# A change to a kernel

A Trainium2 kernel in raw Bass. Each change is traced through the code before it is run; then its result is given, and at the end why.

## The inputs

From the reference program:

~~~python
kernel_name = 'mk_adaln_ffn_d1_seqx_r8_534d3f'
~~~

The reference program's inputs, by name, type and shape:

~~~text
x: float32 [128, 32, 512]
cond_512: float32 [128, 64]
L0_cond_weights: float32 [4, 32, 32, 3]
L0_cond_biases: float32 [4, 32]
L0_cond_mod_w: float32 [4, 32, 64]
L0_cond_mod_b: float32 [4, 32]
L0_ffn_gate_w: float32 [16, 512]
L0_ffn_bias: float32 [16]
L0_ffn_Wg: float32 [16, 256, 512]
L0_ffn_Wu: float32 [16, 256, 512]
L0_ffn_Wd: float32 [16, 512, 256]
L0_ffn_Sg: float32 [256, 512]
L0_ffn_Su: float32 [256, 512]
L0_ffn_Sd: float32 [512, 256]
~~~

## The kernel

This version passes the check below. Parts that the changes do not touch are left out, as marked.

~~~python
from contextlib import ExitStack
import concourse.bass as bass
from concourse import mybir
P = 128
F32 = mybir.dt.float32
F32R = mybir.dt.float32r
BF16 = mybir.dt.bfloat16
I32 = mybir.dt.int32
U32 = mybir.dt.uint32
ALU = mybir.AluOpType
ACT = mybir.ActivationFunctionType
AX_X = mybir.AxisListType.X
def mk_adaln_ffn(nc, x, style, cw, cb, mod_w, mod_b, gate_w, ebias, Wg, Wu, Wd, Sg, Su, Sd, out):
    B, C, L = x.shape
    NL, _, _, K = cw.shape
    SD = style.shape[1]
    E, I, H = Wg.shape
    TOPK = 4
    T = B * C
    G = T // P
    NB = P // C
    HC = H // P
    IC = I // P
    JOB = 2 * P
    MAXJOBS = T // JOB
    assert 2 * MAXJOBS == T // P
    COLS = T // P
    PAD = 2 * P
    TAPS = (3, 6, 3, 6)
    TAP0 = (0, 3, 9, 12)
    NT = sum(TAPS)
    UP, SAME, DOWN, SQ = K, K + 1, K + 3, K + 7
    NM = K + 7
    Q = P // C
    W = 2 * L // Q
    SCALE = 1.0 / float(C * K * K) ** 0.5
    assert L == 512 and H == L and C * NB == P and 2 * I == 512 and NL == 4 and K == 3
    JOBS = TOPK * T // JOB + E
    WBANK = (2, 3, 6, 7, 0, 1)
    SHARED_WBANK = (2, 3, 6, 7, 4, 5)
    BK = (1 / 8, 3 / 8, 3 / 8, 1 / 8)
    UPK = tuple(2 * b for b in BK)
    x_rows = x.rearrange("b c l -> (b c) l")
    h_rows = nc.dram_tensor("h_rows", [T + PAD, H], F32, kind="Internal").ap()
    lists = nc.dram_tensor("lists", [P * E * COLS, 2], F32, kind="Internal").ap()
    with ExitStack() as ctx:
        def sb(name, shape, dt=F32):
            return ctx.enter_context(nc.sbuf_tensor(name, shape, dt))
        def sem(name):
            return ctx.enter_context(nc.semaphore(name))
        bank = [ctx.enter_context(nc.psum_tensor(f"bank{i}", [P, 512], F32)) for i in range(8)]
# ... lines 52 to 87 left out
        wraw = sb("wraw", [P, 2 * IC, H])
        wdraw = sb("wdraw", [P, HC, I])
# ... lines 90 to 128 left out
        cnt = sb("cnt", [P, E])
        over = sb("over", [P, E, E])
        njobs = sb("njobs", [P, E])
        before = sb("before", [P, E + 1, E])
# ... lines 133 to 141 left out
        table = sb("table", [P, E + 1, 5], I32)
# ... lines 143 to 162 left out
        S = {n: sem(n) for n in names}
        LANDS = {nc.gpsimd.engine: "pool", nc.scalar.engine: "act", nc.vector.engine: "dve", nc.tensor.engine: "pe"}
        def land(eng):
            eng.sem_inc(S[f"landed_{LANDS[eng.engine]}"], 1)
        def products(pe, hi, lo, hi_wait=None, lo_wait=None):
            for passes, wait in ((hi, hi_wait), (lo, lo_wait)):
                if wait is not None:
                    pe.wait_ge(*wait)
                for dst, a, b, start, stop in passes:
                    r = pe.matmul(dst, a, b, start=start, stop=stop)
            return r
        def in_passes(dst, fixed, data, fixed_first, first, last):
            order = (lambda f, x: (f, x)) if fixed_first else (lambda f, x: (x, f))
            hi = [(dst,) + order(f[a], x[0]) for f, x in zip(fixed, data) for a in range(2)]
            lo = [(dst,) + order(f[0], x[1]) for f, x in zip(fixed, data)]
            hi = [p + (first and n == 0, False) for n, p in enumerate(hi)]
            lo = [p + (False, last and n == len(lo) - 1) for n, p in enumerate(lo)]
            return hi, lo
        def in_lists(value, least, most):
            return nc.s_assert_within(value, least, most, skip_runtime_bounds_check_because=
                                      "an expert has at most MAXJOBS jobs, so its columns are its own in the lists")
        def routed(eng, expert):
            eng.wait_ge(S["table_ready"], 1)
            turns = eng.value_load(meta[0:1, 0:1], min_val=1, max_val=E // 2)
            experts = eng.value_load(meta[0:1, 1:2], min_val=1, max_val=E)
            with eng.Fori(0, turns) as p:
                for u in range(2):
                    i = p * 2 + u
                    def one():
                        first = eng.value_load(table[0:1, bass.ds(i, 1), 2], min_val=0, max_val=JOBS)
                        end = eng.value_load(table[0:1, bass.ds(i, 1), 3], min_val=1, max_val=JOBS)
                        expert(i, first, end, 1 - u)
                    if u == 0:
                        one()
                    else:
                        with eng.If(i < experts):
                            one()
        MATRICES = ((0, 0, K), (1, SAME, 2), (2, DOWN, 4), (None, UP, 1))
        def wbank(n, c):
            return bank[(SHARED_WBANK if isinstance(n, int) and n == 0 else WBANK)[c]]
        def matrices(eng, blocks, copy):
            for q in blocks:
                rows = slice(C * q, C * q + C)
                copy(big[rows, 0:K, q, :], mats[rows, 0:K])
                copy(big[rows, SQ:SQ + 4, q, :], mats[rows, NT:NT + 4])
                lo, hi = max(0, 2 * q - 4), min(Q, 2 * q + 2)
                copy(big[rows, UP, lo:hi, :], mats[rows, TAP0[1] + 4 - 2 * q + lo:TAP0[1] + 4 - 2 * q + hi])
                for at, many, l, back in ((SAME, 2, 2, q), (DOWN, 4, 3, 2 * q + 1)):
                    for m in range(many):
                        lo, hi = max(0, back - Q * m), min(Q, back - Q * m + TAPS[l])
                        if lo < hi:
                            tap = TAP0[l] + Q * m - back
                            r = copy(big[rows, at + m, lo:hi, :], mats[rows, tap + lo:tap + hi])
            return r
        def of_matrices(src, at, m):
            return big[:, at:at + m].rearrange("p t q c -> p (t q c)") if src is None else bank[src][:, 0:m * P]
        block = ctx.enter_context(nc.Block())
        @block.sync
        def _(sp):
# ... lines 222 to 227 left out
            sp.dma_start(gnat[:], gate_w).then_inc(S["gate_loaded"], 16)
            sp.dma_start(wraw[:, 0:IC, :], Sg.rearrange("(m p) h -> p m h", p=P)).then_inc(S["raw_loaded"], 16)
            sp.dma_start(wraw[:, IC:, :], Su.rearrange("(m p) h -> p m h", p=P)).then_inc(S["raw_loaded"], 16)
            sp.dma_start(wdraw[:], Sd.rearrange("(m p) i -> p m i", p=P)).then_inc(S["raw_loaded"], 16)
            sp.dma_start(xraw[:, 1, :], x_rows[P:2 * P, :]).then_inc(S["x_loaded1"], 16)
            for g in range(2):
# ... lines 234 to 238 left out
            def stack(g):
                sp.wait_ge(S["x1_ready"], g * 2 + 2)
                if not (isinstance(g, int) and g == 0):
                    sp.wait_ge(S["l1_done"], g * 2)
                for q, (plane, src, dst) in enumerate(((1, 0, 1), (0, 0, 0), (1, 0, 0), (0, 1, 0))):
                    n = W - src - dst
                    for b in range(NB):
                        sp.dma_start(x1[C * q:C * q + C, :, b, dst:dst + n].bitcast(F32),
                                     x1p[C * b:C * b + C, :, plane, src:src + n].bitcast(F32)).then_inc(S["x1_stacked"], 16)
            stack(0)
            def body(g, par, k, head=False, tail=0):
                if tail < 2:
                    if tail < 1:
                        sp.wait_ge(S["x0_hi"], g + 1)
                        sp.wait_ge(S["x0_lo"], g + 1)
                        sp.dma_start(xraw[:, par, :], x_rows[bass.ds(P * (g + 2), P), :]).then_inc(S[f"x_loaded{par}"], 16)
                    if tail < 1 or g < G - 1:
                        stack(g + 1)
                if not head:
                    sp.wait_ge(S["o_ready"], g)
                    sp.dma_start(out[bass.ds(P * (g - 1), P), :], orow[:, 1 - par, :]).then_inc(S[f"o_written{1 - par}"], 16)
                    if tail < 1:
                        sp.dma_start(xbase[:, 1 - par, :], x_rows[bass.ds(P * (g + 1), P), :]).then_inc(S[f"base_loaded{1 - par}"], 16)
                if tail < 2:
                    sp.wait_ge(S["h_ready"], g + 1)
                    for q in range(Q):
                        sp.dma_start(h_rows[bass.ds(P * g, P), q * (L // Q):(q + 1) * (L // Q)].rearrange("(b c) w -> c b w", b=NB),
                                     hrow[C * q:C * q + C, par]).then_inc(S[f"h_written{par}"], 16)
            body(0, 0, 0, head=True)
            body(1, 1, None)
            body(2, 0, None)
            with sp.Fori(1, (G - 4) // 2) as it:
                for u in range(2):
                    body(it * 2 + (1 + u), (1 + u) % 2, None)
            body(G - 3, 1, None)
            body(G - 2, 0, None, tail=1)
            sp.dma_start(xbase[:, 1, :], x_rows[P * (G - 1):P * G, :]).then_inc(S["base_loaded1"], 16)
            body(G - 1, 1, None, tail=1)
            body(G, 0, None, tail=2)
            sp.wait_ge(S["scattered0"], 16 * TOPK * (G // 2))
            sp.wait_ge(S["scattered1"], 16 * TOPK * (G // 2))
            sp.dma_start(all_lists[:], lists.rearrange("(p n) w -> p n w", p=P)).then_inc(S["lists_loaded"], 16)
            def load_expert(i):
                number = sp.value_load(table[0:1, bass.ds(i, 1), 0], min_val=0, max_val=E - 1)
                sp.dma_start(wraw[:, 0:IC, :], Wg[bass.ds(number, 1)].rearrange("a (m p) h -> p (a m) h", p=P)).then_inc(S["raw_loaded"], 16)
                sp.dma_start(wraw[:, IC:, :], Wu[bass.ds(number, 1)].rearrange("a (m p) h -> p (a m) h", p=P)).then_inc(S["raw_loaded"], 16)
                sp.dma_start(wdraw[:], Wd[bass.ds(number, 1)].rearrange("a (m p) i -> p (a m) i", p=P)).then_inc(S["raw_loaded"], 16)
            sp.wait_ge(S["w_t"], HC + IC)
            sp.wait_ge(S["table_ready"], 1)
            load_expert(0)
            experts = sp.value_load(meta[0:1, 1:2], min_val=1, max_val=E)
            with sp.Fori(0, experts) as i:
                sp.wait_ge(S["w_t"], (i + 2) * (HC + IC))
                load_expert(i + 1)
            sp.wait_ge(S["raw_loaded"], (experts + 2) * 48)
            sp.sem_inc(S["landed_sp"], 1)
        @block.gpsimd
        def _(pool):
            pool.iota(iota_ei[:], pattern=[[1, E]], base=0, channel_multiplier=0).then_inc(S["iota_done"], 1)
            pool.iota(iota_b[:], pattern=[[1, E + 1]], base=0, channel_multiplier=0).then_inc(S["iota_done"], 1)
            pool.iota(tok_i[:], pattern=[[0, 1]], base=0, channel_multiplier=1).then_inc(S["iota_done"], 1)
            pool.iota(pad_i[:], pattern=[[P, 2]], base=T, channel_multiplier=1).then_inc(S["iota_done"], 1)
            pool.memset(ident[:], 0.0).then_inc(S["iota_done"], 1)
# ... lines 302 to 310 left out
            for n in range(PAD // P):
                pool.dma_start(out[T + P * n:T + P * n + P, :], zrow[:]).then_inc(S[f"b_added{n}"], 16)
            def scatter(g, par):
                pool.wait_ge(S["place_ready"], g + 1)
                land(pool)
                for k in range(TOPK):
                    pool.indirect_dma_start(
                        out=lists, out_offset=bass.IndirectOffsetOnAxis(ap=place[:, par, k:k + 1], axis=0),
                        in_=entry[:, par, k, :], in_offset=None).then_inc(S[f"scattered{par}"], 16)
            with pool.Fori(0, G // 2) as it:
                for u in range(2):
# ... lines 322 to 326 left out
            def column(i):
                return pool.value_load(table[0:1, bass.ds(i, 1), 1], min_val=0, max_val=(E - 1) * COLS)
            def gather(u):
                pool.indirect_dma_start(out=xg[:, u, :], out_offset=None, in_=h_rows,
                                        in_offset=bass.IndirectOffsetOnAxis(ap=gid[:, u, :], axis=0)).then_inc(S[f"b_gathered{u}"], 16)
            start = column(0)
            for u in range(2):
                pool.tensor_copy(gid[:, u, :], all_ids[:, bass.ds(start + u, 1)]).then_inc(S["gather_id"], 1)
            pool.wait_ge(S["gather_id"], 2)
            for u in range(2):
# ... lines 337 to 339 left out
            def add(u):
                pool.indirect_dma_start(out=out, out_offset=bass.IndirectOffsetOnAxis(ap=sid[:, u, :], axis=0),
                                        in_=yb[:, u, :], in_offset=None, compute_op=ALU.add).then_inc(S[f"b_added{u}"], 16)
            def add_second(j):
                pool.wait_ge(S["scatter_id"], j * 3 + 1)
                land(pool)
                pool.tensor_copy(sid[:, 1, :], sid_next[:]).then_inc(S["scatter_id"], 1)
                pool.wait_ge(S["scatter_id"], j * 3 + 2)
                pool.wait_ge(S["b_y"], j * 2 + 2)
                land(pool)
                add(1)
            def job(j, here, ahead):
                for u in range(2):
                    pool.wait_ge(S[f"b_gathered{u}"], 16 * (j + 1))
                    land(pool)
                    pool.tensor_copy(gid[:, u, :], all_ids[:, bass.ds(ahead + u, 1)]).then_inc(S["gather_id"], 1)
                for u in range(2):
                    pool.wait_ge(S["gather_id"], j * 2 + (3 + u))
                    pool.wait_ge(S["b_xt_t"], j * 2 + (1 + u))
                    land(pool)
                    gather(u)
                add_second(j)
                pool.tensor_copy(sid_next[:], all_ids[:, bass.ds(here + 1, 1)]).then_inc(S["scatter_id"], 1)
                pool.wait_ge(S["b_added0"], 16 * (j + 1))
                land(pool)
                pool.tensor_copy(sid[:, 0, :], all_ids[:, bass.ds(here, 1)]).then_inc(S["scatter_id"], 1)
                pool.wait_ge(S["b_added1"], 16 * (j + 2))
                pool.wait_ge(S["scatter_id"], j * 3 + 4)
                pool.wait_ge(S["b_y"], j * 2 + 3)
                land(pool)
                add(0)
# ... lines 371 to 388 left out
        def _(act):
            def weights_hi(n, b, c):
                dst = wup[b][0][:, c, :] if c < HC else wdn[b][0][:, c - HC, :]
                act.wait_ge(S["w_t"], n * (HC + IC) + (c + 1))
                act.activation(dst, wbank(n, c)[:], ACT.Copy).then_inc(S["w_hi"], 1)
            for q in range(Q):
# ... lines 395 to 399 left out
            for n, (src, at, m) in enumerate(MATRICES):
                act.wait_ge(S["diag_t"], n + 1) if src is not None else act.wait_ge(S["mats_ready"], 2)
                act.activation(cwt[0][:, at:at + m, :].rearrange("p t m -> p (t m)"), of_matrices(src, at, m),
                               ACT.Copy).then_inc(S["wts_hi"], 1)
            def first_in(g, par, k):
                act.wait_ge(S[f"x_loaded{par}"], 16 * (k + 1))
                land(act)
                act.activation(x0[0][:, 1:L + 1], xraw[:, par, :], ACT.Copy, scale=own[:, 0, bass.ds(g, 1)]).then_inc(S["x0_hi"], 1)
            def evac(g, samples, src, dst, l, done):
                for n, b in enumerate(samples):
                    r = act.activation(dst[:, n], src[:, n], ACT.Identity, scale=cA[:, l, bass.ds(g * NB + b, 1)],
                                       bias=cB[:, l, bass.ds(g * NB + b, 1)])
                r.then_inc(done, 1)
            def layer0(g):
                act.wait_ge(S["l0_done"], g + 1)
                if not (isinstance(g, int) and g == 0):
                    act.wait_ge(S["x1_ready"], g * 2)
                land(act)
                act.activation(t1[:], bank[0][:].rearrange("p (w two) -> p two w", two=2), ACT.Identity,
                               scale=own[:, 1, bass.ds(g, 1)], bias=own[:, 2, bass.ds(g, 1)]).then_inc(S["t1_ready"], 1)
            def body(g, par, k, tail=0):
                early = isinstance(g, int)
                stage = not (early and g == 0)
                if tail < 1:
                    layer0(g + 1)
                if stage:
                    act.wait_ge(S["xt_t"], g)
                    act.activation(xt[0][:, 0].rearrange("p q (b c) -> p q b c", b=NB),
                                   bank[5][:].rearrange("p (b q c) -> p q b c", b=NB, q=Q), ACT.Copy).then_inc(S["xt_hi"], 1)
                if tail < 2:
                    for ph in range(2):
                        act.wait_ge(S["l1_done"], g * 2 + (ph + 1))
                        if stage:
                            act.wait_ge(S["x2_ready"], g * 4 - 2 + 2 * ph)
                        land(act)
                        evac(g, (2 * ph, 2 * ph + 1), bank[1 + ph][:].rearrange("p (b w) -> p b w", b=2),
                             t2[:, 2 * ph:2 * ph + 2, :], 1, S["t2_ready"])
                if stage:
                    act.wait_ge(S["up_done"], g)
                    if not (early and g == 1):
                        act.wait_ge(S["z_ready"], g - 1)
                    act.activation(sg[:, 0, :], bank[6][:, 0:I], ACT.Sigmoid).then_inc(S["sg_ready"], 1)
                if tail < 1 and not (early and g == G - 2):
                    act.wait_ge(S["l0_done"], g + 2)
                    first_in(g + 2, par, k[0] + 1)
                for ph in range(2):
                    if ph == 1 and stage:
                        act.wait_ge(S["zt_t"], g)
                        act.activation(zt[0][:, 0].rearrange("p c t -> p (c t)"), bank[7][:, 0:I], ACT.Copy).then_inc(S["zt_hi"], 1)
                    if tail < 2:
                        act.wait_ge(S["l2_done"], g * 2 + (ph + 1))
                        if stage:
                            act.wait_ge(S["x3_ready"], g * 4 - 2 + 2 * ph)
                        land(act)
                        evac(g, (2 * ph, 2 * ph + 1), bank[3 + ph][:].rearrange("p (b w) -> p b w", b=2),
                             t3[:, 2 * ph:2 * ph + 2, 1:W + 1], 2, S["t3_ready"])
                if stage:
                    act.wait_ge(S["logit_ready"], g)
                    if not (early and g == 1):
                        act.wait_ge(S["mask_ready"], g - 1)
                    act.activation(sig[:], logit[:], ACT.Sigmoid).then_inc(S["sig_ready"], 1)
                if tail < 2:
                    act.wait_ge(S["l3_done"], g + 1)
                    if not (early and g < 2):
                        act.wait_ge(S[f"h_written{par}"], k[0] * (16 * Q))
                        act.wait_ge(S["xt_t"], g - 1)
                    land(act)
                    evac(g, range(NB), bank[1][:].rearrange("p (b w) -> p b w", b=NB), hrow[:, par], 3, S["h_ready"])
# ... lines 468 to 475 left out
            layer0(0)
            first_in(1, 1, 0)
            for c in range(HC + IC):
                weights_hi(0, 0, c)
            for g in range(3):
                body(g, g % 2, (g // 2, (g + 1) // 2))
            with act.Fori(0, (G - 6) // 2) as it:
                body(it * 2 + 3, 1, (it + 1, it + 2))
                body(it * 2 + 4, 0, (it + 2, it + 2))
            for g in range(G - 3, G + 1):
                body(g, g % 2, (g // 2, (g + 1) // 2), tail=max(0, g - G + 2))
            def turned_in(j, u):
                act.wait_ge(S["b_xt_t"], j * 2 + (u + 1))
                act.activation(xt[0][:, u].rearrange("p c t -> p (c t)"), bank[4 + u][:], ACT.Copy).then_inc(S["b_xt_hi"], 1)
            for c in range(HC + IC):
                weights_hi(1, 1, c)
            for u in range(2):
                turned_in(0, u)
            def job(j, ahead, b):
                def w(*chunks):
                    for c in chunks if ahead is not None else ():
                        weights_hi(ahead, 1 - b, c)
                def gate(u):
                    act.wait_ge(S["b_up"], j * 2 + (u + 1))
                    act.activation(sg[:, u, :], bank[u][:, 0:I], ACT.Sigmoid).then_inc(S["b_sg"], 1)
                def z_in(u):
                    act.wait_ge(S["b_zt_t"], j * 2 + (u + 1))
                    act.activation(zt[0][:, u].rearrange("p c t -> p (c t)"), bank[2 + u][:, 0:I], ACT.Copy).then_inc(S["b_zt_hi"], 1)
                w(0, 1)
                gate(0)
                w(2, 3)
                z_in(0)
                gate(1)
                turned_in(j + 1, 0)
                w(4)
                z_in(1)
                turned_in(j + 1, 1)
                w(5)
            def expert(i, first, end, b):
                job(first, i + 2, b)
                with act.If(first + 1 < end):
                    with act.Fori(first + 1, end) as j:
                        job(j, None, b)
                land(act)
            routed(act, expert)
        @block.vector
        def _(dve):
            count = [0]
            def link(ins):
                ins.then_inc(S["dve_step"], 1)
                count[0] += 1
                dve.wait_ge(S["dve_step"], count[0])
# ... lines 528 to 550 left out
            def owns(n, a):
                for b in range(NB):
                    rows = slice(C * b, C * b + C)
                    r = dve.tensor_copy(own[rows, n, :], a[rows, 0, :].rearrange("p (g b) -> p g b", b=NB)[:, :, b])
                return r
# ... lines 556 to 591 left out
            for n, (src, at, m) in enumerate(MATRICES):
                dve.wait_ge(S["wts_hi"], n + 1)
                dve.tensor_tensor(cwt[1][:, at:at + m, :].rearrange("p t m -> p (t m)"), of_matrices(src, at, m),
                                  cwt[0][:, at:at + m, :].rearrange("p t m -> p (t m)").bitcast(F32), ALU.subtract).then_inc(S["wts_lo"], 1)
            def first_in(g, par, k):
                dve.wait_ge(S["x0_hi"], g + 1)
                dve.scalar_tensor_tensor(out=x0[1][:, 1:L + 1], in0=xraw[:, par, :], scalar=own[:, 0, bass.ds(g, 1)],
                                         in1=x0[0][:, 1:L + 1].bitcast(F32), op0=ALU.mult, op1=ALU.subtract).then_inc(S["x0_lo"], 1)
# ... lines 600 to 615 left out
            dve.tensor_tensor(gwt[:, :, 1, :], bank[6][:, 0:HC * E].rearrange("p (c e) -> p c e", c=HC),
                              gwt[:, :, 0, :].bitcast(F32), ALU.subtract).then_inc(S["wts_lo"], 1)
            def weights_lo(n, b, c):
                dst = wup[b][1][:, c, :] if c < HC else wdn[b][1][:, c - HC, :]
                hi = wup[b][0][:, c, :] if c < HC else wdn[b][0][:, c - HC, :]
                dve.wait_ge(S["w_hi"], n * (HC + IC) + (c + 1))
                dve.tensor_tensor(dst, wbank(n, c)[:], hi.bitcast(F32), ALU.subtract).then_inc(S["w_lo"], 1)
            base = [count[0], 0, None]
            def step(ins):
                base[1] += 1
                ins.then_inc(S["dve_step"], 1)
                dve.wait_ge(S["dve_step"], base[0] + base[1] if base[2] is None else base[2] + base[1])
            def split(hi, lo, src, ready):
                ins = dve.tensor_copy(hi, src)
                ins.then_inc(ready, 1)
                return lambda n: (dve.wait_ge(ready, n), dve.tensor_tensor(lo, src, hi.bitcast(F32), ALU.subtract).then_inc(ready, 1))
            def layer0(g):
                dve.wait_ge(S["t1_ready"], g + 1)
                if not (isinstance(g, int) and g == 0):
                    dve.wait_ge(S["x1_stacked"], g * (16 * Q * NB))
                split(x1p[:, 0], x1p[:, 1], t1[:], S["x1_ready"])(g * 2 + 1)
            def body(g, par, k, tail=0):
                early = isinstance(g, int)
                stage = tail < 3 and not (early and g == 0)
                if tail < 1:
                    first_in(g + 1, 1 - par, None)
                if not (early and g < 2):
                    dve.wait_ge(S["prefix_done"], g - 1)
                    dve.tensor_tensor(cum[:, 1 - par, :], cum[:, par, :], mask[:], ALU.add)
                    step(dve.tensor_tensor(pos[:], bank[7][:, 0:E], region[:], ALU.add))
                    step(dve.tensor_tensor(hotpos[:], hot[:], pos[:].rearrange("p (a e) -> p a e", a=1).broadcast_to([P, TOPK, E]), ALU.mult))
                    step(dve.reduce_sum(key[:], hotpos[:], AX_X))
                    step(dve.tensor_copy(key_i[:], key[:]))
                    dve.tensor_scalar(lane_i[:], key_i[:], P - 1, 9, ALU.bitwise_and, ALU.logical_shift_left)
                    step(dve.tensor_scalar(col_i[:], key_i[:], 7, None, ALU.logical_shift_right))
                    land(dve)
                    dve.tensor_tensor(place[:, par, :], lane_i[:], col_i[:], ALU.add).then_inc(S["place_ready"], 1)
                if tail < 1:
                    layer0(g + 1)
                if stage:
                    dve.wait_ge(S["xt_hi"], g)
                    turned = lambda a: a[:, 0].rearrange("p q (b c) -> p q b c", b=NB)
# ... lines 658 to 686 left out
                if stage:
                    dve.wait_ge(S["logits_done"], g)
                    step(dve.tensor_copy(lpart[:], bank[0][:, E:2 * E]))
                    dve.tensor_tensor(logit[:], bank[0][:, 0:E], lpart[:], ALU.add).then_inc(S["logit_ready"], 1)
                    dve.wait_ge(S["sig_ready"], g)
                    step(dve.tensor_tensor(sc[:], sig[:], biasrow[:], ALU.add))
# ... lines 693 to 699 left out
                    step(dve.tensor_tensor(hot[:], iota_e[:].rearrange("p (a e) -> p a e", a=1).broadcast_to([P, TOPK, E]),
                                           topf[:].rearrange("p (k a) -> p k a", a=1).broadcast_to([P, TOPK, E]), ALU.is_equal))
                    with nc.allow_low_precision(reason="zeros and ones"):
                        dve.reduce_sum(mask[:], hot[:].rearrange("p k e -> p e k"), AX_X).then_inc(S["mask_ready"], 1)
                    if not (early and g < 3):
                        dve.wait_ge(S[f"scattered{1 - par}"], k * (16 * TOPK))
                    dve.tensor_scalar(entry[:, 1 - par, :, 1], top[:, 0:TOPK], trec[:], None, ALU.mult)
                    step(dve.tensor_copy(entry[:, 1 - par, :, 0], tok[:].broadcast_to([P, TOPK])))
                    dve.tensor_scalar(tok[:], tok[:], float(P), None, ALU.add)
                    dve.wait_ge(S["down_done"], g)
                    dve.wait_ge(S[f"base_loaded{1 - par}"], (k + 1) * 16)
                    if not (early and g < 3):
                        dve.wait_ge(S[f"o_written{1 - par}"], k * 16)
                    dve.tensor_tensor(orow[:, 1 - par, :], xbase[:, 1 - par, :], bank[5][:], ALU.add).then_inc(S["o_ready"], 1)
            assert P * E * COLS == P << 9 and COLS * P == T and P == 1 << 7
            layer0(0)
            for c in range(HC + IC):
                weights_lo(0, 0, c)
            for g in range(3):
                body(g, g % 2, (g - 1) // 2)
            start, base[1] = base[0] + base[1], 0
            per_group = 19
            with dve.Fori(0, (G - 6) // 2) as it:
                base[2] = it * (2 * per_group) + start
                body(it * 2 + 3, 1, it + 1)
                assert base[1] == per_group, base[1]
                body(it * 2 + 4, 0, it + 1)
            base[:] = [start + (G - 6) * per_group, 0, None]
            for g in range(G - 3, G + 2):
                body(g, g % 2, (g - 1) // 2, tail=max(0, g - G + 2))
            count[0] = base[0] + base[1]
            dve.wait_ge(S["count_done"], 1)
            wide = lambda a: a.rearrange("p (i a) -> p i a", a=1).broadcast_to([P, a.shape[1], E])
            rows = lambda a: a.rearrange("p (a e) -> p a e", a=1).broadcast_to([P, E + 1, E])
            link(dve.tensor_copy(cnt[:], bank[7][:, 0:E]))
            link(dve.tensor_tensor(over[:], wide(cnt[:]), thresh[:].rearrange("p (a m) -> p a m", a=1).broadcast_to([P, E, E]), ALU.is_gt))
            some = over[:, :, 0]
            dve.tensor_tensor(spread[:, 1], before[:], rows(some), ALU.mult)
            link(dve.reduce_sum(njobs[:], over[:], AX_X))
            dve.reduce_sum(rank[:], spread[:, 1], AX_X)
            link(dve.tensor_tensor(spread[:, 0], before[:], rows(njobs[:]), ALU.mult))
            dve.reduce_sum(job0[:], spread[:, 0], AX_X)
            link(dve.tensor_tensor(found[:], wide(iota_bf[:]), rows(rank[:, 0:E]), ALU.is_equal))
            dve.tensor_scalar(beyond[:], iota_bf[:], rank[:, E:E + 1], job0[:, E:E + 1], ALU.is_ge, ALU.mult)
            dve.tensor_scalar(ahalf[:], iota_e[:, 0:E // 2], 2.0, rank[:, E:E + 1], ALU.mult, ALU.is_lt)
            link(dve.tensor_tensor(found[:], found[:], rows(some), ALU.mult))
            dve.reduce_sum(pairs[:], ahalf[:], AX_X)
            dve.tensor_tensor(spread[:, 2], found[:], rows(iota_e[:]), ALU.mult)
            link(dve.tensor_tensor(spread[:, 3], found[:], rows(job0[:, 0:E]), ALU.mult))
            dve.reduce_sum(order[:], spread[:, 2], AX_X)
            link(dve.reduce_sum(first[:], spread[:, 3], AX_X))
            dve.tensor_copy(meta[:, 0:1], pairs[:])
            dve.tensor_copy(meta[:, 1:2], rank[:, E:E + 1])
            dve.tensor_copy(meta[:, 2:3], job0[:, E:E + 1])
            dve.tensor_copy(table[:, :, 0], order[:])
            dve.tensor_scalar(table[:, :, 1], order[:], float(COLS), None, ALU.mult)
            link(dve.tensor_tensor(first[:], first[:], beyond[:], ALU.add))
            dve.tensor_copy(table[:, :, 2], first[:])
            dve.tensor_scalar(table[:, 0:E, 4], first[:, 1:E + 1], 1.0, None, ALU.subtract)
            dve.tensor_copy(table[:, 0:E, 3], first[:, 1:E + 1]).then_inc(S["table_ready"], 1)
            dve.wait_ge(S["lists_loaded"], 16)
            dve.tensor_copy(all_ids[:], all_lists[:, :, 0]).then_inc(S["ids_ready"], 1)
            def turned_in(j, u):
                dve.wait_ge(S["b_xt_hi"], j * 2 + (u + 1))
                dve.tensor_tensor(xt[1][:, u].rearrange("p c t -> p (c t)"), bank[4 + u][:],
                                  xt[0][:, u].rearrange("p c t -> p (c t)").bitcast(F32), ALU.subtract).then_inc(S["b_xt_lo"], 1)
            dve.memset(tsum[:], 0.0).then_inc(S["b_zt_lo"], 2)
            dve.memset(yb[:, 1, :], 0.0).then_inc(S["b_y"], 2)
            for c in range(HC + IC):
                weights_lo(1, 1, c)
            for u in range(2):
                turned_in(0, u)
            def job(j, ahead, b, at):
                def w(*chunks):
                    for c in chunks if ahead is not None else ():
                        weights_lo(ahead, 1 - b, c)
                def glu(u):
                    dve.wait_ge(S["b_sg"], j * 2 + (u + 1))
                    dve.tensor_tensor(z[:, u, :], sg[:, u, :], bank[u][:, 0:I], ALU.mult).then_inc(S["dve_step"], 1)
                    dve.wait_ge(S["dve_step"], j * 2 + (count[0] + u + 1))
                    dve.tensor_tensor(z[:, u, :], z[:, u, :], bank[u][:, I:2 * I], ALU.mult).then_inc(S["b_z"], 1)
                def z_in(u):
                    dve.wait_ge(S["b_zt_hi"], j * 2 + (u + 1))
                    dve.tensor_tensor(zt[1][:, u].rearrange("p c t -> p (c t)"), bank[2 + u][:, 0:I],
                                      zt[0][:, u].rearrange("p c t -> p (c t)").bitcast(F32), ALU.subtract).then_inc(S["b_zt_lo"], 1)
                def weighted(u):
                    dve.wait_ge(S["b_down"], j * 2 + (u + 1))
                    dve.wait_ge(S[f"b_added{u}"], 16 * (j + 1 + u))
                    dve.tensor_scalar(yb[:, u, :], bank[6 + u][:], all_lists[:, bass.ds(at + u, 1), 1], None,
                                      ALU.mult).then_inc(S["b_y"], 1)
                w(0, 1)
                glu(0)
                w(2, 3)
                z_in(0)
                glu(1)
                turned_in(j + 1, 0)
                w(4)
                z_in(1)
                weighted(0)
                turned_in(j + 1, 1)
                w(5)
                weighted(1)
            def expert(i, first, end, b):
                at = dve.value_load(table[0:1, bass.ds(i, 1), 1], min_val=0, max_val=(E - 1) * COLS)
                job(first, i + 2, b, at)
                with dve.If(first + 1 < end):
                    with dve.Fori(first + 1, end) as j:
                        job(j, None, b, in_lists((j - first) * 2 + at, 0, E * COLS - 2))
                land(dve)
            routed(dve, expert)
        @block.tensor
        def _(pe):
# ... lines 812 to 831 left out
            r.then_inc(S["dem_psum"], 1)
            def turn_weights(n, c):
                if c == 0:
                    pe.wait_ge(S["raw_loaded"], n * 48 + 48)
                for m in range(2 * IC if c < HC else HC):
                    src = wraw[:, m, c:H:HC] if c < HC else wdraw[:, m, P * (c - HC):P * (c - HC) + P]
                    r = pe.transpose(wbank(n, c)[:, P * m:P * m + P], src, ident[:])
                r.then_inc(S["w_t"], 1)
            def expert_passes(u, x, w, chunks, dst):
                return in_passes(dst, [[w[a][:, c, :] for a in range(2)] for c in range(chunks)],
                                 [[x[a][:, u, c, :] for a in range(2)] for c in range(chunks)], False, True, True)
            def up(u, b, dst):
                return expert_passes(u, xt, wup[b], HC, dst)
            def down(u, b, dst):
                return expert_passes(u, zt, wdn[b], IC, dst)
            def turn_z(u, dst):
                for c in range(IC):
                    r = pe.transpose(dst[:, P * c:P * c + P], z[:, u, P * c:P * c + P], ident[:])
                return r
            def layer0(g):
                if isinstance(g, int) and g == 0:
                    pe.wait_ge(S["wts_lo"], len(MATRICES))
                else:
                    pe.wait_ge(S["t1_ready"], g)
                products(pe, *taps(bank[0][:], [(k, x0, k) for k in range(K)]),
                         (S["x0_hi"], g + 1), (S["x0_lo"], g + 1)).then_inc(S["l0_done"], 1)
            def taps(dst, terms):
                return in_passes(dst, [[cwt[a][:, t, :] for a in range(2)] for t, _, _ in terms],
                                 [[planes[a][:, at:at + L] for a in range(2)] for _, planes, at in terms], True, True, True)
            def columns(dst, terms):
                return in_passes(dst, [[cwt[a][0:n, m, :] for a in range(2)] for m, n, _ in terms],
                                 [[data(a) for a in range(2)] for _, _, data in terms], True, True, True)
            def body(g, par, tail=0):
                early = isinstance(g, int)
                stage = tail < 3 and not (early and g == 0)
                if not (early and g < 2):
                    pe.wait_ge(S["mask_ready"], g - 1)
                    pe.wait_ge(S["zt_lo"], g - 1)
                    pe.matmul(bank[7][:, 0:E], tri[:], mask[:], start=True, stop=False)
                    pe.matmul(bank[7][:, 0:E], ones[:], cum[:, par, :], start=False, stop=True).then_inc(S["prefix_done"], 1)
                if tail < 1:
                    if not (early and g < 2):
                        pe.wait_ge(S["logit_ready"], g - 1)
                    layer0(g + 1)
                if stage:
                    pe.wait_ge(S["h_ready"], g)
                    if not (early and g == 1):
                        pe.wait_ge(S["o_ready"], g - 1)
                    for c in range(HC):
                        r = pe.transpose(bank[5][:, P * c:P * c + P], hrow[:, 1 - par, c, :], ident[:])
                    r.then_inc(S["xt_t"], 1)
                if tail < 2:
                    if stage:
                        pe.wait_ge(S["h_ready"], g)
                        pe.wait_ge(S["t2_ready"], g * 2)
                    for ph in range(2):
                        both = slice(2 * ph, 2 * ph + 2)
                        products(pe, *columns(bank[1 + ph][:].rearrange("p (b w) -> p b w", b=2),
                                              [(UP, P, lambda a: x1[:, a, both, :])]),
                                 (S["x1_stacked"], (g + 1) * (16 * Q * NB))).then_inc(S["l1_done"], 1)
                if stage:
                    if not (early and g == 1):
                        pe.wait_ge(S["z_ready"], g - 1)
                    products(pe, *up(0, 0, bank[6][:]), (S["xt_hi"], g), (S["xt_lo"], g)).then_inc(S["up_done"], 1)
                if tail < 2:
                    if stage:
                        pe.wait_ge(S["t3_ready"], g * 2)
                    for ph in range(2):
# ... lines 900 to 912 left out
                if stage:
                    if tail < 1:
                        pe.wait_ge(S["t1_ready"], g + 2)
                    elif not (early and g == 1):
                        pe.wait_ge(S["logit_ready"], g - 1)
                    for c in range(HC):
                        if c == HC - 1:
# ... lines 920 to 933 left out
            pe.wait_ge(S["sqrt_done"], 1)
            for c in range(HC + IC):
                turn_weights(0, c)
            for g in range(3):
                body(g, g % 2)
            with pe.Fori(0, (G - 6) // 2) as it:
                body(it * 2 + 3, 1)
                body(it * 2 + 4, 0)
            body(G - 3, 1)
            body(G - 2, 0)
            body(G - 1, 1, tail=1)
            body(G, 0, tail=2)
            body(G + 1, 1, tail=3)
            pe.wait_ge(S["place_ready"], G)
            pe.matmul(bank[7][:, 0:E], ones[:], cum[:, G % 2, :], start=True, stop=True).then_inc(S["count_done"], 1)
            def turn_in(j, u):
                pe.wait_ge(S[f"b_gathered{u}"], 16 * (j + 1))
                if isinstance(j, int):
                    pe.wait_ge(S["o_ready"], G)
                else:
                    pe.wait_ge(S["b_xt_lo"], j * 2 + (u - 1))
                for c in range(HC):
                    r = pe.transpose(bank[4 + u][:, P * c:P * c + P], xg[:, u, P * c:P * c + P], ident[:])
                r.then_inc(S["b_xt_t"], 1)
            for c in range(HC + IC):
                turn_weights(1, c)
            for u in range(2):
                turn_in(0, u)
            pe.wait_ge(S["w_lo"], 2 * (HC + IC))
            def job(j, ahead, b):
                def w(*chunks):
                    for c in chunks if ahead is not None else ():
                        turn_weights(ahead, c)
                def w_taken(n):
                    if ahead is not None:
                        pe.wait_ge(S["w_lo"], ahead * (HC + IC) + n)
                pe.wait_ge(S["b_zt_lo"], j * 2 + 2)
                w(0, 1)
                products(pe, *up(0, b, bank[0][:]), (S["b_xt_hi"], j * 2 + 1), (S["b_xt_lo"], j * 2 + 1)).then_inc(S["b_up"], 1)
                pe.wait_ge(S["b_y"], j * 2 + 2)
                w(2, 3)
                of_hi, of_lo = up(1, b, bank[1][:])
                products(pe, of_hi, [], (S["b_xt_hi"], j * 2 + 2))
                w_taken(1)
                pe.wait_ge(S["b_z"], j * 2 + 1)
                turn_z(0, bank[2]).then_inc(S["b_zt_t"], 1)
                products(pe, [], of_lo, None, (S["b_xt_lo"], j * 2 + 2)).then_inc(S["b_up"], 1)
                turn_in(j + 1, 0)
                w(4)
                w_taken(3)
                products(pe, *down(0, b, bank[6][:]), (S["b_zt_hi"], j * 2 + 1), (S["b_zt_lo"], j * 2 + 3)).then_inc(S["b_down"], 1)
                pe.wait_ge(S["b_z"], j * 2 + 2)
                turn_z(1, bank[3]).then_inc(S["b_zt_t"], 1)
                turn_in(j + 1, 1)
                w(5)
                w_taken(4)
                products(pe, *down(1, b, bank[7][:]), (S["b_zt_hi"], j * 2 + 2), (S["b_zt_lo"], j * 2 + 4)).then_inc(S["b_down"], 1)
                w_taken(HC + IC)
            def expert(i, first, end, b):
                job(first, i + 2, b)
                with pe.If(first + 1 < end):
                    with pe.Fori(first + 1, end) as j:
                        job(j, None, b)
                land(pe)
            routed(pe, expert)
_INS = ["x", "cond_512", "L0_cond_weights", "L0_cond_biases", "L0_cond_mod_w", "L0_cond_mod_b", "L0_ffn_gate_w",
        "L0_ffn_bias", "L0_ffn_Wg", "L0_ffn_Wu", "L0_ffn_Wd", "L0_ffn_Sg", "L0_ffn_Su", "L0_ffn_Sd"]
def kernel(**inputs):
# ... lines 1002 to 1007 left out
    for name in _INS:
        a = _np.ascontiguousarray(inputs[name])
        arrays[f"in_{name}"] = a
        args.append(nc.dram_tensor(f"in_{name}", a.shape, _mybir.dt.from_np(a.dtype), kind="ExternalInput").ap())
    B, C, L = inputs["x"].shape
    out = nc.dram_tensor("out_rows", [B * C + 256, L], _mybir.dt.float32, kind="ExternalOutput").ap()
# ... lines 1014 to 1017 left out
~~~

## The check

Each version is built for the chip and then run in the instruction-level simulator with its race detector on. The run must end, and the outputs must be finite and agree with the reference within bounds. A version can fail by a data race, a semaphore race, a deadlock, NaN or inf, wrong values, a read of memory that it has not written, or a refusal by the build. The simulator fills memory that was never written with NaN and refuses most reads of bytes that still belong to an earlier tile.

## Change 1, to the kernel above

~~~diff
--- before.py
+++ after.py
@@ -36,8 +36,8 @@
     SCALE = 1.0 / float(C * K * K) ** 0.5
     assert L == 512 and H == L and C * NB == P and 2 * I == 512 and NL == 4 and K == 3
     JOBS = TOPK * T // JOB + E
-    WBANK = (2, 3, 6, 7, 0, 1)
-    SHARED_WBANK = (2, 3, 6, 7, 4, 5)
+    WBANK = (2, 3, 6, 7, 0, 2)
+    EARLY_WBANK = ((2, 3, 6, 7, 4, 5), (1, 2, 3, 6, 0, 4))
     BK = (1 / 8, 3 / 8, 3 / 8, 1 / 8)
     UPK = tuple(2 * b for b in BK)
     x_rows = x.rearrange("b c l -> (b c) l")
@@ -199,7 +199,7 @@
                             one()
         MATRICES = ((0, 0, K), (1, SAME, 2), (2, DOWN, 4), (None, UP, 1))
         def wbank(n, c):
-            return bank[(SHARED_WBANK if isinstance(n, int) and n == 0 else WBANK)[c]]
+            return bank[(EARLY_WBANK[n] if isinstance(n, int) else WBANK)[c]]
         def matrices(eng, blocks, copy):
             for q in blocks:
                 rows = slice(C * q, C * q + C)
@@ -264,9 +264,15 @@
                     for q in range(Q):
                         sp.dma_start(h_rows[bass.ds(P * g, P), q * (L // Q):(q + 1) * (L // Q)].rearrange("(b c) w -> c b w", b=NB),
                                      hrow[C * q:C * q + C, par]).then_inc(S[f"h_written{par}"], 16)
+            def load_expert(number):
+                sp.dma_start(wraw[:, 0:IC, :], Wg[bass.ds(number, 1)].rearrange("a (m p) h -> p (a m) h", p=P)).then_inc(S["raw_loaded"], 16)
+                sp.dma_start(wraw[:, IC:, :], Wu[bass.ds(number, 1)].rearrange("a (m p) h -> p (a m) h", p=P)).then_inc(S["raw_loaded"], 16)
+                sp.dma_start(wdraw[:], Wd[bass.ds(number, 1)].rearrange("a (m p) i -> p (a m) i", p=P)).then_inc(S["raw_loaded"], 16)
             body(0, 0, 0, head=True)
             body(1, 1, None)
             body(2, 0, None)
+            sp.wait_ge(S["w_t"], HC + IC)
+            load_expert(0)
             with sp.Fori(1, (G - 4) // 2) as it:
                 for u in range(2):
                     body(it * 2 + (1 + u), (1 + u) % 2, None)
@@ -278,18 +284,11 @@
             sp.wait_ge(S["scattered0"], 16 * TOPK * (G // 2))
             sp.wait_ge(S["scattered1"], 16 * TOPK * (G // 2))
             sp.dma_start(all_lists[:], lists.rearrange("(p n) w -> p n w", p=P)).then_inc(S["lists_loaded"], 16)
-            def load_expert(i):
-                number = sp.value_load(table[0:1, bass.ds(i, 1), 0], min_val=0, max_val=E - 1)
-                sp.dma_start(wraw[:, 0:IC, :], Wg[bass.ds(number, 1)].rearrange("a (m p) h -> p (a m) h", p=P)).then_inc(S["raw_loaded"], 16)
-                sp.dma_start(wraw[:, IC:, :], Wu[bass.ds(number, 1)].rearrange("a (m p) h -> p (a m) h", p=P)).then_inc(S["raw_loaded"], 16)
-                sp.dma_start(wdraw[:], Wd[bass.ds(number, 1)].rearrange("a (m p) i -> p (a m) i", p=P)).then_inc(S["raw_loaded"], 16)
-            sp.wait_ge(S["w_t"], HC + IC)
             sp.wait_ge(S["table_ready"], 1)
-            load_expert(0)
             experts = sp.value_load(meta[0:1, 1:2], min_val=1, max_val=E)
             with sp.Fori(0, experts) as i:
                 sp.wait_ge(S["w_t"], (i + 2) * (HC + IC))
-                load_expert(i + 1)
+                load_expert(sp.value_load(table[0:1, bass.ds(i + 1, 1), 0], min_val=0, max_val=E - 1))
             sp.wait_ge(S["raw_loaded"], (experts + 2) * 48)
             sp.sem_inc(S["landed_sp"], 1)
         @block.gpsimd
@@ -484,11 +483,11 @@
                 body(it * 2 + 4, 0, (it + 2, it + 2))
             for g in range(G - 3, G + 1):
                 body(g, g % 2, (g // 2, (g + 1) // 2), tail=max(0, g - G + 2))
+            for c in range(HC + IC):
+                weights_hi(1, 1, c)
             def turned_in(j, u):
                 act.wait_ge(S["b_xt_t"], j * 2 + (u + 1))
                 act.activation(xt[0][:, u].rearrange("p c t -> p (c t)"), bank[4 + u][:], ACT.Copy).then_inc(S["b_xt_hi"], 1)
-            for c in range(HC + IC):
-                weights_hi(1, 1, c)
             for u in range(2):
                 turned_in(0, u)
             def job(j, ahead, b):
@@ -509,8 +508,8 @@
                 turned_in(j + 1, 0)
                 w(4)
                 z_in(1)
+                w(5)
                 turned_in(j + 1, 1)
-                w(5)
             def expert(i, first, end, b):
                 job(first, i + 2, b)
                 with act.If(first + 1 < end):
@@ -637,8 +636,6 @@
             def body(g, par, k, tail=0):
                 early = isinstance(g, int)
                 stage = tail < 3 and not (early and g == 0)
-                if tail < 1:
-                    first_in(g + 1, 1 - par, None)
                 if not (early and g < 2):
                     dve.wait_ge(S["prefix_done"], g - 1)
                     dve.tensor_tensor(cum[:, 1 - par, :], cum[:, par, :], mask[:], ALU.add)
@@ -706,6 +703,9 @@
                     dve.tensor_scalar(entry[:, 1 - par, :, 1], top[:, 0:TOPK], trec[:], None, ALU.mult)
                     step(dve.tensor_copy(entry[:, 1 - par, :, 0], tok[:].broadcast_to([P, TOPK])))
                     dve.tensor_scalar(tok[:], tok[:], float(P), None, ALU.add)
+                if tail < 1 and not (early and g == G - 2):
+                    first_in(g + 2, par, None)
+                if stage:
                     dve.wait_ge(S["down_done"], g)
                     dve.wait_ge(S[f"base_loaded{1 - par}"], (k + 1) * 16)
                     if not (early and g < 3):
@@ -713,6 +713,7 @@
                     dve.tensor_tensor(orow[:, 1 - par, :], xbase[:, 1 - par, :], bank[5][:], ALU.add).then_inc(S["o_ready"], 1)
             assert P * E * COLS == P << 9 and COLS * P == T and P == 1 << 7
             layer0(0)
+            first_in(1, 1, None)
             for c in range(HC + IC):
                 weights_lo(0, 0, c)
             for g in range(3):
@@ -731,7 +732,8 @@
             dve.wait_ge(S["count_done"], 1)
             wide = lambda a: a.rearrange("p (i a) -> p i a", a=1).broadcast_to([P, a.shape[1], E])
             rows = lambda a: a.rearrange("p (a e) -> p a e", a=1).broadcast_to([P, E + 1, E])
-            link(dve.tensor_copy(cnt[:], bank[7][:, 0:E]))
+            dve.tensor_copy(cnt[:, 1:E], bank[7][:, 1:E])
+            link(dve.tensor_scalar(cnt[:, 0:1], bank[7][:, 0:1], 1.0, None, ALU.max))
             link(dve.tensor_tensor(over[:], wide(cnt[:]), thresh[:].rearrange("p (a m) -> p a m", a=1).broadcast_to([P, E, E]), ALU.is_gt))
             some = over[:, :, 0]
             dve.tensor_tensor(spread[:, 1], before[:], rows(some), ALU.mult)
@@ -757,6 +759,8 @@
             dve.tensor_copy(table[:, :, 2], first[:])
             dve.tensor_scalar(table[:, 0:E, 4], first[:, 1:E + 1], 1.0, None, ALU.subtract)
             dve.tensor_copy(table[:, 0:E, 3], first[:, 1:E + 1]).then_inc(S["table_ready"], 1)
+            for c in range(HC + IC):
+                weights_lo(1, 1, c)
             dve.wait_ge(S["lists_loaded"], 16)
             dve.tensor_copy(all_ids[:], all_lists[:, :, 0]).then_inc(S["ids_ready"], 1)
             def turned_in(j, u):
@@ -765,8 +769,6 @@
                                   xt[0][:, u].rearrange("p c t -> p (c t)").bitcast(F32), ALU.subtract).then_inc(S["b_xt_lo"], 1)
             dve.memset(tsum[:], 0.0).then_inc(S["b_zt_lo"], 2)
             dve.memset(yb[:, 1, :], 0.0).then_inc(S["b_y"], 2)
-            for c in range(HC + IC):
-                weights_lo(1, 1, c)
             for u in range(2):
                 turned_in(0, u)
             def job(j, ahead, b, at):
@@ -795,9 +797,9 @@
                 turned_in(j + 1, 0)
                 w(4)
                 z_in(1)
+                w(5)
                 weighted(0)
                 turned_in(j + 1, 1)
-                w(5)
                 weighted(1)
             def expert(i, first, end, b):
                 at = dve.value_load(table[0:1, bass.ds(i, 1), 1], min_val=0, max_val=(E - 1) * COLS)
@@ -881,6 +883,8 @@
                         r = pe.transpose(bank[5][:, P * c:P * c + P], hrow[:, 1 - par, c, :], ident[:])
                     r.then_inc(S["xt_t"], 1)
                 if tail < 2:
+                    if early and g == 0:
+                        pe.wait_ge(S["w_lo"], HC + IC)
                     if stage:
                         pe.wait_ge(S["h_ready"], g)
                         pe.wait_ge(S["t2_ready"], g * 2)
@@ -943,6 +947,9 @@
             body(G - 2, 0)
             body(G - 1, 1, tail=1)
             body(G, 0, tail=2)
+            pe.wait_ge(S["logit_ready"], G)
+            for c in range(HC + IC):
+                turn_weights(1, c)
             body(G + 1, 1, tail=3)
             pe.wait_ge(S["place_ready"], G)
             pe.matmul(bank[7][:, 0:E], ones[:], cum[:, G % 2, :], start=True, stop=True).then_inc(S["count_done"], 1)
@@ -955,11 +962,9 @@
                 for c in range(HC):
                     r = pe.transpose(bank[4 + u][:, P * c:P * c + P], xg[:, u, P * c:P * c + P], ident[:])
                 r.then_inc(S["b_xt_t"], 1)
-            for c in range(HC + IC):
-                turn_weights(1, c)
+            pe.wait_ge(S["w_lo"], 2 * (HC + IC))
             for u in range(2):
                 turn_in(0, u)
-            pe.wait_ge(S["w_lo"], 2 * (HC + IC))
             def job(j, ahead, b):
                 def w(*chunks):
                     for c in chunks if ahead is not None else ():
@@ -968,6 +973,7 @@
                     if ahead is not None:
                         pe.wait_ge(S["w_lo"], ahead * (HC + IC) + n)
                 pe.wait_ge(S["b_zt_lo"], j * 2 + 2)
+                w_taken(0)
                 w(0, 1)
                 products(pe, *up(0, b, bank[0][:]), (S["b_xt_hi"], j * 2 + 1), (S["b_xt_lo"], j * 2 + 1)).then_inc(S["b_up"], 1)
                 pe.wait_ge(S["b_y"], j * 2 + 2)
@@ -984,11 +990,10 @@
                 products(pe, *down(0, b, bank[6][:]), (S["b_zt_hi"], j * 2 + 1), (S["b_zt_lo"], j * 2 + 3)).then_inc(S["b_down"], 1)
                 pe.wait_ge(S["b_z"], j * 2 + 2)
                 turn_z(1, bank[3]).then_inc(S["b_zt_t"], 1)
+                w(5)
                 turn_in(j + 1, 1)
-                w(5)
                 w_taken(4)
                 products(pe, *down(1, b, bank[7][:]), (S["b_zt_hi"], j * 2 + 2), (S["b_zt_lo"], j * 2 + 4)).then_inc(S["b_down"], 1)
-                w_taken(HC + IC)
             def expert(i, first, end, b):
                 job(first, i + 2, b)
                 with pe.If(first + 1 < end):
~~~

### Trace

1. The hunks, in order.
 - Bank tables: `WBANK` becomes (2,3,6,7,0,2); `EARLY_WBANK` gives (2,3,6,7,4,5) for n=0 and (1,2,3,6,0,4) for n=1.
 - `wbank`: integer n picks the early table.
 - SP: `load_expert` takes a number; `load_expert(0)` moves to after `body(2, 0, None)`; touches `wraw`, `wdraw`, `raw_loaded`, `w_t`.
 - SP tail: the load loop reads `table` at i+1.
 - ACT: `weights_hi(1,1,c)` moves only in text; in `job`, `w(5)` goes before `turned_in(j + 1, 1)`.
 - DVE: `first_in` moves from the head of `body` (g+1) to late in `body` (g+2), with `first_in(1, 1, None)` before the loop; touches `x0[1]`, `xraw`, `x0_lo`.
 - DVE: `cnt` is written in two pieces, column 0 through `ALU.max` with 1.
 - DVE: `weights_lo(1,1,c)` moves to right after `table_ready`; in `job`, `w(5)` goes before `weighted(0)`.
 - PE: `w_lo` wait of 6 in body 0; `turn_weights(1,c)` moves before `body(G + 1)` behind `logit_ready` G; the `w_lo` wait of 12 goes before `turn_in(0,u)`; `w_taken(0)` is added, `w_taken(HC + IC)` removed, `w(5)` precedes `turn_in(j + 1, 1)`.

2. Sizes: H=512 gives HC=4; I=256 gives IC=2; six chunks per weight set. Jobs pass `ahead = i + 2` with `i = p * 2 + u`, a loop expression, so `isinstance(n, int)` holds only for n=0 and n=1. The early table has exactly those two rows, so no index runs over.

3. DVE `first_in` counts. The prologue makes 0 (unprinted setup) and 1; body g makes g+2 for g=0..G-3, since g=G-2 is skipped and later bodies have tail≥1. That is one per group up to G-1. `par` fits: (g+2)%2 equals g%2. ACT's condition, `if tail < 1 and not (early and g == G - 2)`, is identical. `first_in` calls no `step`, so `per_group = 19` stands.

4. Can `x0[1]` be overwritten while PE still reads it? DVE waits `x0_hi` g+3 for group g+2. ACT raises that only after `act.wait_ge(S["l0_done"], g + 2)`, which follows the lo products of group g+1. For group 1, ACT's `layer0(0)` has waited `l0_done` 1 before its `first_in(1, 1, 0)`. Closed in both places. SP refills `xraw` for g+2 after `x0_lo` g+1, which now arrives earlier, and ACT's `x_loaded` wait covers the reading of it.

5. Does moving it later starve anyone? PE `layer0(g+1)` in body g needs `x0_lo` g+2, made in DVE body g-1. There DVE must first get `logits_done` g-1 and `sig_ready` g-1, which come from PE and ACT body g-1. ACT's `x0_hi` g+2 comes in its body g-1 after `up_done` g-1 and `l0_done` g+1, from PE body g-1. The order is acyclic. In body 0, `layer0(1)` uses x0 values from the two prologues.

6. The prologue previously got an ordering from this: `x0_lo` 2 came after `weights_lo(0,...)` on DVE, so PE's L1 writes to banks 1 and 2 waited for the shared weights. That is now lost, since `first_in(1,1)` precedes the weights. The added `pe.wait_ge(S["w_lo"], HC + IC)` in body 0 precedes the L1 products. Only `layer0(1)` comes before it, in bank 0, which is not in row 0 of `EARLY_WBANK`. ACT does `weights_hi(0)` before its body 0 and DVE does `weights_lo(0)` before its own, so the wait is met.

7. SP's early load. `sp.wait_ge(S["w_t"], HC + IC)` precedes it, so all transposes reading shared `wraw`/`wdraw` are done. Could its increments satisfy the shared wait of 48? They are issued only after PE passed that wait. Totals run 48, 96, then (i+3)*48 in the loop, matching `n * 48 + 48` and the final `(experts + 2) * 48`.

8. Is expert 0 truly the first in the sorted order? Column 0 of `cnt` is at least 1, so `over[:, 0, 0]` is true if the first threshold is 0; the thresholds' setup is unprinted. Rank counts active experts before, so rank[0]=0 and `order[0]`=0. When expert 0 has no tokens it gets one job over padding entries of its list, which `JOBS = TOPK * T // JOB + E` allows for. The list fill is in unprinted lines, but every partly filled job depends on it already.

9. The split `cnt`: the copy of columns 1:E has no link; the `tensor_scalar` after it does. Is the copy complete when `over` reads it? The skill's VectorE page warns that same-engine read-after-write needs a semaphore. The queue is strict FIFO by the Trainium skill's PSUM page, and the link's increment comes from the later instruction's completion. The code's `spread[:, 1]` product, unlinked before a linked `njobs` reduce and then read, uses the same relation, as do the `evac` groups that signal only on the last activation. Both inputs are single PSUM operands with fp32 SBUF output; legal. The number of links is unchanged.

10. PE `turn_weights(1,c)` after body(G): banks 1,2,3,6,0,4. Last readers: bank 1 is layer 3's `evac`, giving `h_ready` G, awaited by body(G)'s transposes. Banks 3 and 4 are read by earlier ACT evacs, ahead of that one in ACT's order. Bank 6 is read by the sigmoid and the z products, in front of `logit_ready` G on DVE (part of that stretch is unprinted; z feeds the down product of the same group). Bank 0 holds the logits, whose reader raises `logit_ready`. Banks 5 and 7, still live for `orow` and the prefix, are absent.

11. Waiting chain there: `raw_loaded` 96 comes from SP after body 2. body(G+1) then does the prefix in bank 7, DVE makes `place_ready` G, PE gives `count_done`, DVE builds the table, then `weights_lo(1)` with `w_hi` 12 from ACT. PE's `w_lo` 12 is only before `turn_in(0,u)`, and DVE needs nothing from that before the weights. No cycle. Bank 4 chunk 5 is thereby consumed before `turn_in` writes bank 4; bank 5 waits on `o_ready` G.

12. Job with ahead, bank 2 three times: chunk 0, then `turn_z(0, bank[2])` after `w_taken(1)`, then chunk 5. Chunk 5 follows down(0), whose waits are `b_zt_hi` 2j+1 and `b_zt_lo` 2j+3; the initial 2 plus z_in(0) makes 2j+3, so both readers are done. Trip j=0: 3 is reached only by z_in(0). Bank 3 for `turn_z(1)` is covered by `w_taken(3)`, bank 7 by `w_taken(4)`, bank 0 chunk 4 by `b_z` 2j+1.

13. The removed `w_taken(HC + IC)`: what if the next job has `ahead=None`? Its bank 0 write follows `b_zt_lo` j*2+2, from the prior z_in(1), after `w(4)` on DVE. Its bank 2 write in `turn_z(0)` follows `b_y` j*2+2; with the initial 2, that is the prior `weighted(1)`, after `w(5)` on DVE. Closed. If the next job starts expert i+1, `w_taken(0)` asks `w_lo` ≥ (i+3)*6, all sets through n=i+2, the set it uses. That comes before its chunk 0 in bank 2 and its `up`.

14. Could the moved `w(5)` deadlock? PE issues chunk 5 after `b_z` 2j+2, given by glu(1), earlier on DVE. ACT and DVE both meet it after z_in(1) and before `turned_in(j + 1, 1)`. But z_in(1) needs `turn_z(1)`, which PE issues before `w(5)`. `weighted(0)` then needs down(0), already issued. No engine waits for a later item of another.

15. Nothing found fails. The riskiest new access is chunk 5 in bank 2 with the trailing wait gone; `pe.wait_ge(S["b_y"], j * 2 + 2)` closes it inside an expert and `w_taken(0)` between experts. The remaining doubt lies in unprinted lines around body's z and logits stages. The forecast is a pass.

Verdict before the run: it passes the check (chance of passing: 85 in 100).

### Result

The version passed the check.

## Why change 1 passed

A near version failed with a data race:

~~~text
PsumBankConflict: PSUM bank conflict (core 0): PE WRITE(bank2) and the earlier Activation READ(bank2) both use PSUM bank 2, partitions 0-31, and nothing orders them: the earlier instruction is Activation instruction #34 and engine PE is only synchronized with Activation instructions through #33.
Prior Instruction I-890 : ACT Activation wait:S[w_t]>=1 out=[dt.float32r@wup0_hi_set:[[2048, 128], [1, 512]]] in=[dt.float32@bank2_set:[[512, 128], [1, 512]], 0, 1, 0] func=ActivationFunctionType.Copy  update:S[w_hi]++1
[cut]
~~~

From that version to this one:

~~~diff
--- before.py
+++ after.py
@@ -884,4 +884,6 @@
                     r.then_inc(S["xt_t"], 1)
                 if tail < 2:
+                    if early and g == 0:
+                        pe.wait_ge(S["w_lo"], HC + IC)
                     if stage:
                         pe.wait_ge(S["h_ready"], g)
~~~

The easiest place to break is the prologue, where the shared weights pass through bank 2. For n=0, `wbank` gives `EARLY_WBANK[0]`, (2,3,6,7,4,5). PE transposes chunk 0 into bank 2, ACT copies it with `weights_hi(0, 0, c)`, and DVE reads it again in `weights_lo(0, 0, c)`. PE body 0 then writes `bank[1 + ph]`, which is bank 2 at ph=1.

In the starting kernel, DVE ran `first_in(1, 1, None)` at the head of its body 0, after all six `weights_lo`. PE's `layer0(1)` waits for `x0_lo` 2, so that wait also covered the weight reads. The change runs `first_in(1, 1, None)` before the weights, so `x0_lo` 2 no longer implies them.

The added lines `if early and g == 0:` and `pe.wait_ge(S["w_lo"], HC + IC)` restore the order. Each `w_lo` follows a `w_hi`, so a count of 6 covers both readers. The near version lacks exactly these lines, and its message names a PE write to bank2 against the ACT read with `S[w_t]>=1` into `wup0_hi_set`: chunk 0. The PE instruction is not printed; it is likely the L1 product at ph=1. The deciding rule comes from the message and the PSUM page: two engines' accesses to one bank and quadrant must be ordered.

The trace in hindsight. The forecast was right. Step 6 decided it: it found that moving `first_in(1, 1, None)` ahead of the weights loses the old ordering, and that the `w_lo` wait of 6 replaces it. The near version's message confirms this for ACT's chunk 0 read of bank 2. Step 8 rested on unprinted threshold and list setup, and step 10 partly on unprinted lines around z and the logits. The simulator pass settles those doubts for the simulated run only. Step 9's unlinked `cnt` copy also passed there; on a chip this is not run.

To carry over. When a producer's signal is moved ahead of other work on its queue, list every PSUM bank whose reuse relied on that signal also covering the work, and find the explicit wait that now covers each.
